# A change to a kernel

A Trainium2 kernel in raw Bass. Each change is traced through the code before it is run; then its result is given, and at the end why.

## The inputs

From the reference program:

~~~python
kernel_name = 'mk_xattn_ffn_d1_seqx_r4_3c2c3c'
~~~

The reference program's inputs, by name, type and shape:

~~~text
x: float32 [16, 256, 256]
ctx_1024: float32 [16, 256, 256]
L0_xattn_ifgate_w: float32 [16, 768]
L0_xattn_ifgate_b: float32 [16]
L0_xattn_outnorm_w: float32 [256]
L0_ffn_w1_w: float32 [1024, 256]
L0_ffn_w1_s: float32 [1024]
L0_ffn_w2_w: float32 [1024, 256]
L0_ffn_w2_s: float32 [1024]
L0_ffn_h1_w: float32 [1024, 1024]
L0_ffn_h1_s: float32 [1024]
L0_ffn_h2_w: float32 [1024, 1024]
L0_ffn_h2_s: float32 [1024]
L0_ffn_w3_w: float32 [256, 1024]
L0_ffn_w3_s: float32 [256]
~~~

## The kernel

This version passes the check below. Parts that the changes do not touch are left out, as marked.

~~~python
from contextlib import ExitStack
import numpy as np
import concourse.bass as bass
from concourse import mybir
ALU = mybir.AluOpType
ACT = mybir.ActivationFunctionType
AX = mybir.AxisListType
F32 = mybir.dt.float32
F32R = mybir.dt.float32r
BF16 = mybir.dt.bfloat16
I32 = mybir.dt.int32
P = 128
BATCH, SEQ, DIM = 16, 256, 256
HEADS, DH = 8, 32
HID = 1024
TILES = SEQ // P
CH = DIM // P
KH = HID // P
ROWGRP = P // DH
DV = DH + 1
CAP = 15.0
SCORE_SCALE = float(1.0 / np.sqrt(DH))
BACKEND_EPS, RMS_EPS, LN_EPS = 5e-05, 1e-06, 1e-05
MASKED = 1e30
RSQRT_SEED = 0x5F3759DF
UNIT = 1024
# ... lines 27 to 31 left out
UNITS = UNIT_W3 + KH * DIM // UNIT
COLS = UNITS * UNIT
LOADS = ((0, 2), (0, 2), (1, 2), (1, 2), (1, 1), (1, 3), (2, 4), (2, 4), (3, 2))
LAYERS = 4
GELU = 4
STAGE = 4
COMPARE = COLS // BATCH
ROW_G, ROW_FLOOR, ROW_CHUNK = 0, 32, 64
ROWS = ROW_CHUNK + HEADS
GATE_COLS = ROW_FLOOR + HEADS
RSQRT_STEPS = 11
NORM_STEPS = TILES + 2 + RSQRT_STEPS
MIX_STEPS = 7 + RSQRT_STEPS
SCAN_STEPS = 6
RESIDUAL_STEPS = 3
LAST_BANKS = (2, 3)
LEAD = 2
def build(nc, x, ctx_tok, ctx_t, gate_w, gate_b, outnorm_w, w_cols, scales, w3_s, out):
    with ExitStack() as stack:
        def sb(name, shape, dt=F32):
            return stack.enter_context(nc.sbuf_tensor(name, shape, dt))
        def sem(name):
            return stack.enter_context(nc.semaphore(name))
        x1_kept = nc.dram_tensor("x1_kept", [BATCH, P, TILES, DIM], F32, kind="Internal").ap()
        m_rows = nc.dram_tensor("m_rows", [HEADS, SEQ], F32, kind="Internal").ap()
        wgt = sb("wgt", [P, COLS], F32R)
        stage = sb("stage", [P, STAGE * UNIT])
# ... lines 59 to 65 left out
        h_f = sb("h_f", [P, 2, SEQ])
        gelu_f = sb("gelu_f", [P, GELU, SEQ])
# ... lines 68 to 73 left out
        gw = sb("gw", [P, 2 * CH, GATE_COLS])
        gb_in = sb("gb_in", [GATE_COLS, 1])
        gb = sb("gb", [GATE_COLS, 1])
        x_in = sb("x_in", [P, TILES, DIM])
        x1 = sb("x1", [P, TILES, DIM])
        x1_ffn = sb("x1_ffn", [P, TILES, DIM])
        x_res = sb("x_res", [P, TILES, DIM])
        y_out = sb("y_out", [P, TILES, DIM])
        ctxT = sb("ctxT", [P, CH, SEQ])
# ... lines 83 to 86 left out
        zT = sb("zT", [P, CH, SEQ])
# ... lines 88 to 90 left out
        m_all = sb("m_all", [P, HEADS, SEQ])
# ... lines 92 to 109 left out
        ps_f = [stack.enter_context(nc.psum_tensor(f"ps_f{n}", [P, 2, SEQ], F32)) for n in range(4)]
        ps_a = [stack.enter_context(nc.psum_tensor(f"ps_a{n}", [P, 512], F32)) for n in range(4)]
        s_alone = sem("s_alone")
        s_gb0 = sem("s_gb0")
        s_cleared = sem("s_cleared")
# ... lines 115 to 118 left out
        s_wgt = [sem(f"s_wgt{n}") for n in range(LAYERS)]
        s_raw = sem("s_raw")
        s_inexact = sem("s_inexact")
        s_inexact_sum = sem("s_inexact_sum")
        s_inexact_all = sem("s_inexact_all")
        s_general = sem("s_general")
        s_unit = [sem(f"s_unit{n}") for n in range(STAGE)]
        s_x1in = sem("s_x1in")
        s_xin = sem("s_xin")
        s_ctxT = sem("s_ctxT")
        s_v = sem("s_v")
        s_norm1 = sem("s_norm1")
        s_z = sem("s_z")
        s_xres = sem("s_xres")
        s_zT = sem("s_zT")
        s_zTe = sem("s_zTe")
        s_gate = sem("s_gate")
        s_gact = sem("s_gact")
        s_scan = sem("s_scan")
        s_mst = sem("s_mst")
        s_mall = sem("s_mall")
        s_decay = sem("s_decay")
        s_decay_early = sem("s_decay_early")
        s_mask = sem("s_mask")
        s_colT = sem("s_colT")
        s_cols = sem("s_cols")
        s_ecols = sem("s_ecols")
        s_floor = sem("s_floor")
        s_exp = sem("s_exp")
        s_qk = sem("s_qk")
        s_smat = sem("s_smat")
# ... lines 150 to 172 left out
        s_gelu = sem("s_gelu")
        s_hi = sem("s_hi")
        s_lo = sem("s_lo")
        s_ymm = sem("s_ymm")
        s_ysc = sem("s_ysc")
        s_y = sem("s_y")
        s_out = sem("s_out")
        def early(j):
            return isinstance(j, int) and j == 1
        def bank(j, n):
            return ps_f[n][:].rearrange("p a t -> p (a t)") if early(j) else ps_a[n][:]
        def normed(j):
            return gelu_f[:, 0:CH] if early(j) else zT[:]
        def x1_ready(j):
            return RESIDUAL_STEPS * (j + 1)
        def reuse(eng, semaphore, value):
            if not (isinstance(value, int) and value == 0):
                eng.wait_ge(semaphore, value)
        ORDER = [u for n in range(N_W1) for u in (UNIT_W1 + n, UNIT_W2 + n)] + list(range(UNIT_H1, UNITS))
        PER_SLOT = [len(range(n, UNITS, STAGE)) for n in range(STAGE)]
        def weights_in(eng, layer):
            eng.wait_ge(s_wgt[layer], 16 * sum(n == layer for n, _ in LOADS))
        def unit_landed(i, u):
            q = ORDER.index(u)
            return s_unit[q % STAGE], 16 * (PER_SLOT[q % STAGE] * i + q // STAGE + 1)
        def if_general(eng, path):
            eng.wait_ge(s_general, 1)
            with eng.If(eng.value_load(general[0:1, 0:1]) != 0):
                with eng.Fori(0, BATCH) as i:
                    path(i)
        block = stack.enter_context(nc.Block())
        def load_x(eng, j):
            reuse(eng, s_xres, j)
            eng.sem_inc(s_alone, 1)
            eng.dma_start(x_in[:], x[bass.ds(j, 1)].rearrange("b p t d -> (b p) t d")).then_inc(s_xin, 16)
        def shift(eng, t):
            part = m_all[:, :, t * P:(t + 1) * P]
            g = cols[:, t, ROW_G:ROW_G + HEADS].rearrange("p (h o) -> p h o", o=1).to_broadcast([P, HEADS, P])
            return eng.tensor_tensor(part, part, g, ALU.subtract)
        def load_ctxT(eng, j):
            reuse(eng, s_qk, j)
            eng.sem_inc(s_alone, 1)
            eng.dma_start(ctxT[:], ctx_t[bass.ds(j, 1)].rearrange("b p c t -> (b p) c t")).then_inc(s_ctxT, 16)
        def load_v(eng, j):
            reuse(eng, s_pv, TILES * j)
            eng.sem_inc(s_alone, 1)
            eng.dma_start(v_aug[:], ctx_tok[bass.ds(j, 1)].rearrange("b p t h d -> (b p) t h d")).then_inc(s_v, 16)
        def spread_max(eng, j):
            eng.wait_ge(s_scan, SCAN_STEPS * j + 3)
            eng.sem_inc(s_alone, 1)
            reuse(eng, s_exp, ROWGRP * j)
            eng.sem_inc(s_alone, 1)
            eng.dma_start(m_rows, m_row[:]).then_inc(s_mst, 16)
            eng.wait_ge(s_mst, 16 * j + 16)
            eng.sem_inc(s_alone, 1)
            eng.dma_start(m_all[:], m_rows.rearrange("(o h) t -> o h t", o=1).to_broadcast([P, HEADS, SEQ])).then_inc(s_mall, 16)
        def keep_x1(eng, j):
            eng.wait_ge(s_resid, x1_ready(j))
            eng.sem_inc(s_alone, 1)
            eng.dma_start(x1_kept[bass.ds(j, 1)].rearrange("b p t d -> (b p) t d"), x1[:]).then_inc(s_x1kept, 16)
        def load_raw(eng, i):
            reuse(eng, s_inexact, i)
            eng.sem_inc(s_alone, 1)
            eng.dma_start(raw, w_cols[:, bass.ds(i * COMPARE, COMPARE)]).then_inc(s_raw, 16)
        @block.sync
        def _(sp):
            load_x(sp, 0)
            sp.dma_start(gw_in[:], gate_w).then_inc(s_const, 16)
            sp.wait_ge(s_gb0, 1)
            sp.dma_start(gb_in[ROW_G:ROW_G + HEADS], gate_b[0]).then_inc(s_const, 16)
            sp.dma_start(gb_in[ROW_FLOOR:ROW_FLOOR + HEADS], gate_b[1]).then_inc(s_const, 16)
            sp.dma_start(gain_b[:], outnorm_w.to_broadcast([P, DIM])).then_inc(s_const, 16)
            load_ctxT(sp, 0)
            load_v(sp, 0)
            sp.dma_start(scl[:], scales).then_inc(s_layer_const, 16)
            sp.dma_start(w3s_b[:], w3_s.to_broadcast([P, DIM])).then_inc(s_layer_const, 16)
            load_x(sp, 1)
            spread_max(sp, 0)
            load_ctxT(sp, 1)
            spread_max(sp, 1)
            load_v(sp, 1)
            load_ctxT(sp, 2)
            load_raw(sp, 0)
            keep_x1(sp, 0)
            load_x(sp, 2)
            load_v(sp, 2)
            with sp.Fori(0, BATCH - LEAD - 1) as i:
                spread_max(sp, i + LEAD)
                keep_x1(sp, i + 1)
                load_x(sp, i + LEAD + 1)
                load_raw(sp, i + 1)
                load_ctxT(sp, i + LEAD + 1)
                load_v(sp, i + LEAD + 1)
            spread_max(sp, BATCH - 1)
            for i in range(BATCH - LEAD - 1, BATCH - 1):
                keep_x1(sp, i + 1)
                load_raw(sp, i + 1)
            sp.wait_ge(s_mst, 16 * BATCH)
            sp.wait_ge(s_x1kept, 16 * BATCH)
            def general_path(i):
# ... lines 273 to 276 left out
                sp.sem_inc(s_alone, 1)
                sp.dma_start(x1[:], x1_kept[bass.ds(i, 1)].rearrange("b p t d -> (b p) t d")).then_inc(s_x1in, 16)
                for q, u in enumerate(ORDER):
                    if q < STAGE:
                        sp.wait_ge(s_ymm, TILES * g)
                    elif q < 2 * STAGE:
                        sp.wait_ge(s_ab, KH * g + (KH // 2 if q < STAGE + 2 else KH))
                    else:
                        sp.wait_ge(s_mm, 2 * KH * g + q - 2 * STAGE + 1)
                    sp.sem_inc(s_alone, 1)
                    sp.dma_start(stage[:, q % STAGE * UNIT:(q % STAGE + 1) * UNIT], w_cols[:, u * UNIT:(u + 1) * UNIT])\
                      .then_inc(s_unit[q % STAGE], 16)
            if_general(sp, general_path)
        @block.gpsimd
        def _(pool):
# ... lines 292 to 294 left out
            pool.wait_ge(s_ident, 2)
            pool.affine_select(out=ident[:], in_=ident[:], compare_op=ALU.not_equal, fill=1.0, base=0,
                               pattern=[[-1, P]], channel_multiplier=1).then_inc(s_ident, 1)
            pool.affine_select(out=head_mask[:], in_=head_mask[:], compare_op=ALU.is_ge, fill=0.0, base=0,
                               pattern=[[0, CH], [-DH, ROWGRP], [0, DV]], channel_multiplier=1).then_inc(s_ident, 1)
            pool.wait_ge(s_ident, 4)
            pool.affine_select(out=head_mask[:], in_=head_mask[:], compare_op=ALU.is_ge, fill=0.0, base=DH - 1,
                               pattern=[[0, CH], [DH, ROWGRP], [0, DV]], channel_multiplier=-1).then_inc(s_ident, 1)
            def mask_future(j, t):
                part = m_all[:, :, t * P:(t + 1) * P]
                pool.affine_select(out=part, in_=part, compare_op=ALU.is_ge, fill=MASKED, base=0,
                                   pattern=[[0, HEADS], [1, P]], channel_multiplier=-1).then_inc(s_mask, 1)
            def mask_decay(j):
                for t in range(TILES):
                    pool.wait_ge(s_decay_early, TILES * j + t + 1)
                    mask_future(j, t)
            def decay_exponents(j):
                pool.wait_ge(s_mall, 16 * j + 16)
                pool.sem_inc(s_alone, 1)
                pool.wait_ge(s_cols, j + 1)
                pool.sem_inc(s_alone, 1)
                for t in range(TILES):
                    shift(pool, t).then_inc(s_decay, 1)
                    pool.wait_ge(s_decay, TILES * (j - LEAD) + t + 1)
                    pool.sem_inc(s_alone, 1)
                    mask_future(j, t)
            def weigh_keys(j):
                pool.wait_ge(s_ecols, j + 1)
                pool.wait_ge(s_v, 16 * j + 16)
                reuse(pool, s_st, j)
                w = e_cols[:, 0, 1, :].rearrange("p (h o) -> p h o", o=1).to_broadcast([P, HEADS, DH])
                pool.tensor_tensor(k_wt[:], v_aug[:, 0, :, 0:DH], w, ALU.mult).then_inc(s_kwt, 1)
            def keep_tokens(j):
                pool.wait_ge(s_z, j + 1)
                reuse(pool, s_resid, x1_ready(j - 1) if not isinstance(j, int) or j else 0)
                pool.sem_inc(s_alone, 1)
                pool.tensor_copy(x_res[:], x_in[:]).then_inc(s_xres, 1)
            def residual(j):
                pool.wait_ge(s_mix, MIX_STEPS * (j + 1))
                rr = rms[:, 3].rearrange("p (h o) -> p h o", o=1).to_broadcast([P, TILES * HEADS, DH])
                pool.tensor_tensor(h_att[:], h_att[:], rr, ALU.mult).then_inc(s_resid, 1)
                pool.wait_ge(s_resid, RESIDUAL_STEPS * j + 1)
                for t in range(TILES):
                    h = h_att[:, t * HEADS:(t + 1) * HEADS].rearrange("p h d -> p (h d)")
                    last = pool.tensor_tensor(h, h, gain_b[:], ALU.mult)
                last.then_inc(s_resid, 1)
                pool.wait_ge(s_resid, RESIDUAL_STEPS * j + 2)
                reuse(pool, s_x1f, j)
                pool.sem_inc(s_alone, 1)
                reuse(pool, s_x1kept, 16 * j)
                pool.sem_inc(s_alone, 1)
                pool.tensor_tensor(x1[:].rearrange("p t d -> p (t d)"), h_att[:].rearrange("p h d -> p (h d)"),
                                   x_res[:].rearrange("p t d -> p (t d)"), ALU.add).then_inc(s_resid, 1)
            def keep_residual(i):
                pool.sem_inc(s_alone, 1)
                pool.tensor_copy(x1_ffn[:], x1[:]).then_inc(s_x1f, 1)
            def store(i, b):
                pool.wait_ge(s_y, TILES * i + TILES)
                pool.sem_inc(s_alone, 1)
                pool.dma_start(out[bass.ds(b, 1)].rearrange("b p t d -> (b p) t d"), y_out[:]).then_inc(s_out, 16)
                pool.wait_ge(s_out, 16 * i + 16)
                pool.sem_inc(s_alone, 1)
            def batch(i, ahead, start):
                pool.wait_ge(s_resid, x1_ready(i))
                keep_residual(i)
                if ahead:
                    residual(i + 1)
                if start:
                    keep_tokens(i + LEAD)
                    decay_exponents(i + LEAD)
                    weigh_keys(i + LEAD)
                store(i, i)
            pool.memset(ones[:], 1.0).then_inc(s_ident, 1)
            def load_weights(loads):
                for n in loads:
                    layer, units = LOADS[n]
                    start = sum(u for _, u in LOADS[:n]) * UNIT
                    part = slice(start, start + units * UNIT)
                    pool.dma_start(wgt[:, part], w_cols[:, part]).then_inc(s_wgt[layer], 16)
            load_weights((0, 1))
            keep_tokens(0)
            load_weights((2, 3))
            pool.wait_ge(s_mall, 16)
            load_weights((4,))
            mask_decay(0)
            load_weights((5,))
            weigh_keys(0)
            pool.wait_ge(s_mall, 32)
            load_weights((6,))
            mask_decay(1)
# ... lines 385 to 393 left out
            def general_path(i):
                pool.wait_ge(s_x1in, 16 * i + 16)
                keep_residual(BATCH + i)
                store(BATCH + i, i)
            if_general(pool, general_path)
        @block.scalar
        def _(act):
            def take_zT(j):
                act.wait_ge(s_zT, j + 1)
                act.activation(normed(j).rearrange("p c t -> p (c t)"), bank(j, 0), ACT.Copy).then_inc(s_zTe, 1)
            def soft_cap(j):
                act.wait_ge(s_gate, j + 1)
                act.activation(rows[ROW_G:ROW_G + HEADS], bank(j, 1)[ROW_G:ROW_G + HEADS, 0:SEQ], ACT.Tanh,
                               bias=gb[ROW_G:ROW_G + HEADS], scale=1.0 / CAP).then_inc(s_gact, 1)
                act.activation(f_row[:], bank(j, 1)[ROW_FLOOR:ROW_FLOOR + HEADS, 0:SEQ], ACT.Tanh,
                               bias=gb[ROW_FLOOR:ROW_FLOOR + HEADS], scale=1.0 / CAP).then_inc(s_gact, 1)
            def softplus(j):
                act.preload_act_table_set("natural_log_exp_and_others")
                act.wait_ge(s_gact, 4 * j + 2)
                act.activation(f_row[:], f_row[:], ACT.Exp, scale=-CAP).then_inc(s_gact, 1)
                act.wait_ge(s_gact, 4 * j + 3)
                act.activation(f_row[:], f_row[:], ACT.Ln, bias=1.0).then_inc(s_gact, 1)
            def take_cols(j):
                act.wait_ge(s_colT, j + 1)
                act.activation(cols[:].rearrange("p t r -> p (t r)"), bank(j, 1)[:, 0:TILES * ROWS], ACT.Copy).then_inc(s_cols, 1)
            def decay(j):
                act.wait_ge(s_cols, j + 1)
                reuse(act, s_num, j)
                for k, r0 in enumerate((ROW_FLOOR, ROW_CHUNK)):
                    last = act.activation(e_cols[:, :, k, :], cols[:, :, r0:r0 + HEADS], ACT.Exp)
                last.then_inc(s_ecols, 1)
                act.wait_ge(s_mask, TILES * (j + 1))
                reuse(act, s_pv, TILES * j)
                for r in range(ROWGRP):
                    d = m_all[:, r:HEADS:ROWGRP, :].rearrange("p c (t q) -> p t c q", q=P)
                    act.activation(smat[:, r], d, ACT.Exp, scale=-1.0).then_inc(s_exp, 1)
            def take_near(j):
                act.wait_ge(s_pv, TILES * j + 1)
                act.activation(num[:, 0].rearrange("p h d -> p (h d)"), bank(j, 0)[:, 0:HEADS * DV], ACT.Copy).then_inc(s_near, 1)
            def take_z2T(j):
                act.wait_ge(s_z2T, j + 1)
                act.activation(z2_hi[:].rearrange("p c t -> p (c t)"), ps_a[0][:], ACT.Copy).then_inc(s_z2hi, 1)
            def silu(i, m):
                act.wait_ge(s_ab, KH * i + m + 1)
                act.activation(silu_a[:, m % 2], ps_f[m % 4][:, 0], ACT.Silu, scale=scl[:, 0, m:m + 1]).then_inc(s_silu, 1)
            def hi_1(i, m):
                act.wait_ge(s_hf, KH * i + m + 1)
                act.activation(h_hi[0][:, m], h_f[:, m % 2], ACT.Copy).then_inc(s_hi1, 1)
            def gelu(i, layer, m):
                n = 2 * KH * i + KH * layer + m
                act.wait_ge(s_mm, n + 1)
                if not (layer == 0 and m < GELU):
                    act.wait_ge(s_lo, n - GELU + 1)
                act.activation(gelu_f[:, m % GELU], ps_f[m % 4][:, 0], ACT.Gelu,
                               scale=scl[:, 2 + layer, m:m + 1]).then_inc(s_gelu, 1)
                act.wait_ge(s_gelu, n + 1)
                act.activation(h_hi[1 - layer][:, m], gelu_f[:, m % GELU], ACT.Copy).then_inc(s_hi, 1)
            def batch(i, ahead, start):
                j = i + LEAD
                for m in range(KH):
                    silu(i, m)
                    if m >= 1:
                        hi_1(i, m - 1)
                    if start and m == 4:
                        take_zT(j)
                hi_1(i, KH - 1)
                if start:
                    soft_cap(j)
                    softplus(j)
                for m in range(KH):
                    gelu(i, 0, m)
                    if start and m == 5:
                        take_cols(j)
                if ahead:
                    take_z2T(i + 1)
                for m in range(KH):
                    gelu(i, 1, m)
                    if start and m == 2:
                        decay(j)
                    if start and m == 6:
                        take_near(j)
            act.preload_act_table_set("exp_and_others")
            act.wait_ge(s_ready, 1)
            take_zT(0)
            soft_cap(0)
            softplus(0)
            take_cols(0)
            take_zT(1)
            decay(0)
            soft_cap(1)
            softplus(1)
            take_near(0)
            take_cols(1)
            decay(1)
            take_near(1)
            take_z2T(0)
            act.wait_ge(s_layer_const, 32)
            with act.Fori(0, BATCH - LEAD) as i:
                batch(i, True, True)
            batch(BATCH - 2, True, False)
            batch(BATCH - 1, False, False)
            def general_path(i):
                take_z2T(BATCH + i)
                batch(BATCH + i, False, False)
            if_general(act, general_path)
        @block.vector
        def _(dve):
            count = {}
            def link(chain, base, ins):
                count[chain] = count.get(chain, 0) + 1
                ins.then_inc(chain, 1)
                dve.wait_ge(chain, base + count[chain])
            def rsqrt(chain, base, work, n):
                v, half, prod, y = (work[:, k, 0:n] for k in range(4))
                link(chain, base, dve.tensor_scalar(half.bitcast(I32), v.bitcast(I32), 1, None, ALU.logical_shift_right))
                link(chain, base, dve.tensor_scalar(y.bitcast(I32), half.bitcast(I32), -1.0, float(RSQRT_SEED), ALU.mult, ALU.add))
                for _ in range(3):
                    link(chain, base, dve.tensor_tensor(prod, y, y, ALU.mult))
                    link(chain, base, dve.scalar_tensor_tensor(prod, prod, -0.5, v, ALU.mult, ALU.mult))
                    link(chain, base, dve.scalar_tensor_tensor(y, prod, 1.5, y, ALU.add, ALU.mult))
            def norm_stats(chain, j, src):
                base = NORM_STEPS * j
                count[chain] = 0
                for t in range(TILES):
                    link(chain, base, dve.bn_stats(stats[:, t], src[:, t]))
                dve.sem_inc(s_alone, 1)
                for t in range(TILES):
                    last = dve.bn_aggr(mv[:, t], stats[:, t])
                link(chain, base, last)
                link(chain, base, dve.tensor_scalar(nw[:, 0, 0:TILES], mv[:, :, 1], LN_EPS, None, ALU.add))
            def norm_rsqrt(chain, j):
                rsqrt(chain, NORM_STEPS * j, nw, TILES)
                assert count[chain] == NORM_STEPS
            def norm_apply(j, src, dst, done):
                for t in range(TILES):
                    last = dve.tensor_scalar(dst[:, t], src[:, t], mv[:, t, 0:1], nw[:, 3, t:t + 1], ALU.subtract, ALU.mult)
                last.then_inc(done, 1)
                dve.wait_ge(done, j + 1)
            def norm_1_stats(j):
                dve.wait_ge(s_xin, 16 * j + 16)
                norm_stats(s_norm1, j, x_in)
            def norm_1_apply(j):
                reuse(dve, s_zT, j)
                norm_apply(j, x_in, z, s_z)
            def norm_2_stats(j):
                dve.wait_ge(s_resid, x1_ready(j))
                norm_stats(s_norm2, j, x1)
            def norm_2_apply(j):
                reuse(dve, s_z2T, j)
                norm_apply(j, x1, z2, s_z2)
            def norm_1(j):
                norm_1_stats(j)
                norm_rsqrt(s_norm1, j)
                norm_1_apply(j)
            def norm_2(j):
                norm_2_stats(j)
                norm_rsqrt(s_norm2, j)
                norm_2_apply(j)
            def scans(j):
                dve.wait_ge(s_gact, 4 * j + 4)
                n = SCAN_STEPS * j
                dve.tensor_tensor_scan(f_row[:], f_row[:], f_row[:], 0.0, ALU.add, ALU.max).then_inc(s_scan, 1)
                dve.wait_ge(s_scan, n + 1)
                g = rows[ROW_G:ROW_G + HEADS]
                dve.scalar_tensor_tensor(g, g, CAP, f_row[:], ALU.mult, ALU.add).then_inc(s_scan, 1)
                dve.wait_ge(s_scan, n + 2)
                reuse(dve, s_mst, 16 * j)
                dve.tensor_tensor_scan(m_row[:], g, g, -MASKED, ALU.max, ALU.max).then_inc(s_scan, 1)
                dve.wait_ge(s_scan, n + 3)
                c = m_row[:, P - 1:P]
                dve.tensor_tensor(rows[ROW_FLOOR:ROW_FLOOR + HEADS], f_row[:], m_row[:], ALU.subtract).then_inc(s_scan, 1)
                dve.tensor_scalar(rows[ROW_CHUNK:ROW_CHUNK + HEADS, 0:P], g[:, 0:P], c, None, ALU.subtract).then_inc(s_scan, 1)
                dve.tensor_scalar(rows[ROW_CHUNK:ROW_CHUNK + HEADS, P:SEQ], m_row[:, P:SEQ], -1.0, c, ALU.mult, ALU.add)\
                   .then_inc(s_scan, 1)
            def decay_shift(j):
                dve.wait_ge(s_mall, 16 * j + 16)
                dve.wait_ge(s_cols, j + 1)
                for t in range(TILES):
                    shift(dve, t).then_inc(s_decay_early, 1)
            def weigh_scores(j, groups):
                if 0 in groups:
                    dve.wait_ge(s_ecols, j + 1)
                    dve.tensor_scalar(floor[:], e_cols[:, :, 0, :], BACKEND_EPS, None, ALU.add).then_inc(s_floor, 1)
                    dve.wait_ge(s_qk, j + 1)
                for r in groups:
                    dve.wait_ge(s_exp, ROWGRP * j + r + 1)
                    s = smat[:, r].rearrange("p t c q -> p (t c q)")
                    dve.scalar_tensor_tensor(s, bank(j, r), SCORE_SCALE, s, ALU.mult, ALU.mult).then_inc(s_smat, 1)
            def take_state(j):
                dve.wait_ge(s_st, j + 1)
                dve.tensor_tensor(state[:], bank(j, 2)[:, 0:CH * ROWGRP * DV],
                                  head_mask[:].rearrange("p c h d -> p (c h d)"), ALU.mult).then_inc(s_state, 1)
            def take_far(j):
                dve.wait_ge(s_farmm, j + 1)
                u = e_cols[:, 1, 1, :].rearrange("p (h o) -> p h o", o=1).to_broadcast([P, HEADS, DV])
                dve.tensor_tensor(far[:], bank(j, 3)[:, 0:HEADS * DV].rearrange("p (h d) -> p h d", d=DV), u, ALU.mult)\
                   .then_inc(s_far, 1)
                dve.wait_ge(s_far, j + 1)
                dve.tensor_tensor(num[:, 1], bank(j, 1)[:, 0:HEADS * DV].rearrange("p (h d) -> p h d", d=DV), far[:], ALU.add)\
                   .then_inc(s_num, 1)
            def mix_divide(j):
                count[s_mix] = 0
                base = MIX_STEPS * j
                n = num[:].rearrange("p t h d -> p (t h) d")
                total = n[:, :, DH]
                dve.wait_ge(s_near, j + 1)
                dve.wait_ge(s_num, j + 1)
                dve.wait_ge(s_floor, j + 1)
                link(s_mix, base, dve.scalar_tensor_tensor(den[:, 0], total, -1.0, total, ALU.mult, ALU.max))
                link(s_mix, base, dve.scalar_tensor_tensor(den[:, 0], den[:, 0], BACKEND_EPS,
                                                           floor[:].rearrange("p t h -> p (t h)"), ALU.add, ALU.max))
                link(s_mix, base, dve.reciprocal(den[:, 1], den[:, 0]))
                per_head = den[:, 1].rearrange("p (h o) -> p h o", o=1).to_broadcast([P, TILES * HEADS, DH])
                link(s_mix, base, dve.tensor_tensor(h_att[:], n[:, :, 0:DH], per_head, ALU.mult))
            def mix_square(j):
                base = MIX_STEPS * j
                link(s_mix, base, dve.tensor_tensor(h_sq[:], h_att[:], h_att[:], ALU.mult))
                link(s_mix, base, dve.tensor_reduce(rms[:, 2], h_sq[:], AX.X, ALU.add))
                link(s_mix, base, dve.tensor_scalar(rms[:, 0], rms[:, 2], 1.0 / DH, RMS_EPS, ALU.mult, ALU.add))
            def mix_rsqrt(j):
                rsqrt(s_mix, MIX_STEPS * j, rms, TILES * HEADS)
                assert count[s_mix] == MIX_STEPS
            def take_z2T(j):
                dve.wait_ge(s_z2hi, j + 1)
                dve.tensor_tensor(z2_lo[:].rearrange("p c t -> p (c t)"), ps_a[0][:],
                                  z2_hi[:].rearrange("p c t -> p (c t)").bitcast(F32), ALU.subtract).then_inc(s_z2lo, 1)
            def swiglu(i, m):
                n = KH * i + m
                dve.wait_ge(s_silu, n + 1)
                if m >= 2:
                    dve.wait_ge(s_lo1, n - 1)
                dve.scalar_tensor_tensor(h_f[:, m % 2], ps_f[m % 4][:, 1], scl[:, 1, m:m + 1], silu_a[:, m % 2],
                                         ALU.mult, ALU.mult).then_inc(s_hf, 1)
            def lo_1(i, m):
                dve.wait_ge(s_hi1, KH * i + m + 1)
                dve.tensor_tensor(h_lo[0][:, m], h_f[:, m % 2], h_hi[0][:, m].bitcast(F32), ALU.subtract).then_inc(s_lo1, 1)
            def lo(i, layer, m):
                dve.wait_ge(s_hi, 2 * KH * i + KH * layer + m + 1)
                dve.tensor_tensor(h_lo[1 - layer][:, m], gelu_f[:, m % GELU], h_hi[1 - layer][:, m].bitcast(F32),
                                  ALU.subtract).then_inc(s_lo, 1)
            def finish(i):
                dve.wait_ge(s_x1f, i + 1)
                for t in range(TILES):
                    dve.wait_ge(s_ymm, TILES * i + t + 1)
                    dve.tensor_tensor(y_out[:, t], ps_f[LAST_BANKS[t]][:, 0], w3s_b[:], ALU.mult).then_inc(s_ysc, 1)
                for t in range(TILES):
                    dve.wait_ge(s_ysc, TILES * (i + 1) + t + 1)
                    dve.tensor_tensor(y_out[:, t], y_out[:, t], x1_ffn[:, t], ALU.add).then_inc(s_y, 1)
            def compare(i):
                for layer in range(LAYERS):
                    weights_in(dve, layer)
                dve.wait_ge(s_raw, 16 * i + 16)
                dve.sem_inc(s_alone, 1)
                dve.scalar_tensor_tensor(marks, raw, 1.0, wgt[:, bass.ds(i * COMPARE, COMPARE)].bitcast(F32),
                                         ALU.mult, ALU.not_equal, accum_out=inexact[:, bass.ds(i, 1)]).then_inc(s_inexact, 1)
                dve.wait_ge(s_inexact, i + 1)
            def decide():
                dve.tensor_reduce(inexact_sum[:], inexact[:], AX.X, ALU.add).then_inc(s_inexact_sum, 1)
                dve.wait_ge(s_inexact_all, 1)
                dve.tensor_scalar(general[:], ps_a[0][0:1, 0:1], 0.0, None, ALU.is_gt).then_inc(s_general, 1)
            def batch(i, ahead, start, more, check=True, last=False):
                j = i + LEAD
                for m in range(KH):
                    swiglu(i, m)
                    if m >= 1:
                        lo_1(i, m - 1)
                lo_1(i, KH - 1)
                if ahead:
                    mix_divide(i + 1)
                    mix_square(i + 1)
                    mix_rsqrt(i + 1)
                for m in range(KH):
                    lo(i, 0, m)
                    if start and m == 0:
                        scans(j)
                    if ahead and m == 4:
                        norm_2_stats(i + 1)
                    if ahead and m == 5:
                        norm_rsqrt(s_norm2, i + 1)
                    if ahead and m == 6:
                        norm_2_apply(i + 1)
                if ahead:
                    take_z2T(i + 1)
                for m in range(KH):
                    lo(i, 1, m)
                    if check and m == 0:
                        compare(i)
                    if last and m == 1:
                        decide()
                    if more and m == 2:
                        norm_1_stats(j + 1)
                    if start and m in (3, 4):
                        weigh_scores(j, range(2 * (m - 3), 2 * (m - 2)))
                    if more and m == 5:
                        norm_rsqrt(s_norm1, j + 1)
                    if more and m == 6:
                        norm_1_apply(j + 1)
                    if start and m == 7:
                        take_state(j)
                        take_far(j)
                finish(i)
            dve.sem_inc(s_ysc, TILES)
            dve.memset(rows[:], 0.0).then_inc(s_cleared, 1)
            dve.memset(gw[:], 0.0).then_inc(s_cleared, 1)
            dve.wait_ge(s_cleared, 2)
            dve.wait_ge(s_ident, 6)
            norm_1_stats(0)
            norm_rsqrt(s_norm1, 0)
            norm_1_apply(0)
            dve.wait_ge(s_const, 16 * 4)
            for k, r0 in enumerate((ROW_G, ROW_FLOOR)):
                w = gw_in[:, :, k * HEADS:(k + 1) * HEADS]
                dve.tensor_copy(gw[:, 0:CH, r0:r0 + HEADS], w[:, 0:CH])
                dve.tensor_tensor(gw[:, CH:2 * CH, r0:r0 + HEADS], w[:, CH:2 * CH], w[:, 2 * CH:3 * CH], ALU.add)
            dve.tensor_scalar(gb[:], gb_in[:], 1.0 / CAP, None, ALU.mult)
            dve.tensor_scalar(gain_b[:], gain_b[:], 1.0, None, ALU.add).then_inc(s_ready, 1)
            dve.wait_ge(s_ready, 1)
            norm_1_stats(1)
            norm_rsqrt(s_norm1, 1)
            scans(0)
            norm_1_apply(1)
            decay_shift(0)
            weigh_scores(0, range(ROWGRP))
            take_state(0)
            scans(1)
            take_far(0)
            mix_divide(0)
            decay_shift(1)
            mix_square(0)
            mix_rsqrt(0)
            weigh_scores(1, range(ROWGRP))
            take_state(1)
            norm_2(0)
            take_far(1)
            take_z2T(0)
            norm_1(2)
            dve.wait_ge(s_layer_const, 32)
            with dve.Fori(0, BATCH - LEAD - 1) as i:
                batch(i, True, True, True)
            batch(BATCH - LEAD - 1, True, True, False)
            batch(BATCH - 2, True, False, False)
            batch(BATCH - 1, False, False, False, last=True)
            def general_path(i):
                g = BATCH + i
                dve.wait_ge(s_x1in, 16 * i + 16)
                norm_stats(s_norm2, g, x1)
                norm_rsqrt(s_norm2, g)
                norm_2_apply(g)
                take_z2T(g)
                batch(g, False, False, False, check=False)
            if_general(dve, general_path)
        @block.tensor
        def _(pe):
            def turn(src, to, done):
                for c in range(CH):
                    for t in range(TILES):
                        col = c * SEQ + t * P
                        last = pe.transpose(to[:, col:col + P], src[:, t, c * P:(c + 1) * P], ident[:])
                last.then_inc(done, 1)
            def turn_z(j):
                pe.wait_ge(s_z, j + 1)
                if not early(j):
                    reuse(pe, s_near, j)
                turn(z, bank(j, 0), s_zT)
            def turn_z2(j):
                pe.wait_ge(s_z2, j + 1)
                turn(z2, ps_a[0][:], s_z2T)
            def gates(j):
                pe.wait_ge(s_zTe, j + 1)
                pe.wait_ge(s_ctxT, 16 * j + 16)
                if not early(j):
                    reuse(pe, s_num, j)
                for c in range(CH):
                    pe.matmul(bank(j, 1)[0:GATE_COLS, 0:SEQ], gw[:, CH + c], ctxT[:, c], start=(c == 0), stop=False)
                for c in range(CH):
                    last = pe.matmul(bank(j, 1)[0:GATE_COLS, 0:SEQ], gw[:, c], normed(j)[:, c], start=False, stop=(c == CH - 1))
                last.then_inc(s_gate, 1)
            def turn_rows(j):
                pe.wait_ge(s_scan, SCAN_STEPS * j + SCAN_STEPS)
                for t in range(TILES):
                    last = pe.transpose(bank(j, 1)[:, t * ROWS:(t + 1) * ROWS], rows[:, t * P:(t + 1) * P], ident[0:ROWS, 0:ROWS])
                last.then_inc(s_colT, 1)
            def scores(j):
                pe.wait_ge(s_cols, j + 1)
                if not early(j):
                    reuse(pe, s_z2lo, j)
                for t in range(TILES):
                    for c in range(CH):
                        for r in range(ROWGRP):
                            d = slice(r * DH, (r + 1) * DH)
                            col = (t * CH + c) * P
                            last = pe.matmul(bank(j, r)[:, col:col + P], ctxT[d, c, t * P:(t + 1) * P],
                                             normed(j)[d, c, t * P:(t + 1) * P], start=True, stop=True)
                last.then_inc(s_qk, 1)
            def make_state(j):
                pe.wait_ge(s_kwt, j + 1)
                pe.wait_ge(s_smat, ROWGRP * j + 3)
                for c in range(CH):
                    h = slice(c * ROWGRP, (c + 1) * ROWGRP)
                    last = pe.matmul(bank(j, 2)[:, c * ROWGRP * DV:(c + 1) * ROWGRP * DV], k_wt[:, h, :], v_aug[:, 0, h, :],
                                     start=True, stop=True)
                last.then_inc(s_st, 1)
            def values(j, tiles):
                pe.wait_ge(s_smat, ROWGRP * j + ROWGRP)
                pe.wait_ge(s_v, 16 * j + 16)
                for t in tiles:
                    for h in range(HEADS):
                        last = pe.matmul(bank(j, t)[:, h * DV:(h + 1) * DV], smat[:, h % ROWGRP, t, h // ROWGRP, :],
                                         v_aug[:, t, h, :], start=True, stop=True)
                    last.then_inc(s_pv, 1)
            def read_state(j):
                pe.wait_ge(s_state, j + 1)
                for c in range(CH):
                    part = slice(c * ROWGRP * DV, (c + 1) * ROWGRP * DV)
                    last = pe.matmul(bank(j, 3)[:, part], normed(j)[:, c, P:SEQ], state[:, part], start=True, stop=True)
                last.then_inc(s_farmm, 1)
            def columns(u, col, width, as_is):
                if as_is:
                    slot = ORDER.index(u) % STAGE
                    return stage[:, slot * UNIT + col:slot * UNIT + col + width]
                return wgt[:, u * UNIT + col:u * UNIT + col + width]
            def moving(a, as_is):
                return a.bitcast(F32) if as_is else a
# ... lines 817 to 861 left out
            def project(i, as_is):
                per = UNIT // DIM
                def part(t, ks):
                    for k in ks:
                        if as_is and k % per == 0:
# ... lines 867 to 875 left out
                for t in range(TILES):
                    part(t, range(KH - 1, KH)).then_inc(s_ymm, 1)
            def count_inexact():
                pe.wait_ge(s_inexact_sum, 1)
                pe.matmul(ps_a[0][0:1, 0:1], inexact_sum[:], ones[:], start=True, stop=True).then_inc(s_inexact_all, 1)
            def batch(i, ahead, start, as_is=False, last=False):
                j = i + LEAD
                weights_in(pe, 0)
                pe.wait_ge(s_z2lo, i + 1)
                for m in range(KH):
                    swiglu(i, m, as_is)
                    if start and m == 2:
                        turn_z(j)
                if start:
                    gates(j)
                def after_2(m):
                    if start and m == 4:
                        turn_rows(j)
                def after_3(m):
                    if ahead and m == -1:
                        turn_z2(i + 1)
                    if start and m == 2:
                        scores(j)
                    if last and m == 3:
                        count_inexact()
                    if start and m == 6:
                        make_state(j)
                        values(j, (0,))
                    if start and m == 7:
                        values(j, (1,))
                        read_state(j)
                weights_in(pe, 1)
                hidden_layer(i, 0, as_is, after_2)
                weights_in(pe, 2)
                hidden_layer(i, 1, as_is, after_3)
                weights_in(pe, 3)
                project(i, as_is)
            def attend(j):
                make_state(j)
                values(j, range(TILES))
                read_state(j)
            pe.wait_ge(s_ident, 6)
            pe.wait_ge(s_cleared, 2)
            turn_z(0)
            pe.wait_ge(s_ready, 1)
            gates(0)
            turn_rows(0)
            scores(0)
            turn_z(1)
            gates(1)
            attend(0)
            turn_rows(1)
            scores(1)
            attend(1)
            turn_z2(0)
            with pe.Fori(0, BATCH - LEAD) as i:
                batch(i, True, True)
            batch(BATCH - 2, True, False)
            batch(BATCH - 1, False, False, last=True)
            def general_path(i):
                turn_z2(BATCH + i)
                batch(BATCH + i, False, False, as_is=True)
            if_general(pe, general_path)
def kernel(x, ctx_1024, L0_xattn_ifgate_w, L0_xattn_ifgate_b, L0_xattn_outnorm_w, L0_ffn_w1_w, L0_ffn_w1_s, L0_ffn_w2_w,
# ... lines 940 to 942 left out
    def tok(a):
        return np.ascontiguousarray(np.asarray(a).reshape(BATCH, TILES, P, DIM).transpose(0, 2, 1, 3))
# ... lines 945 to 947 left out
    ctx_t = np.ascontiguousarray(ctx.reshape(BATCH, SEQ, CH, P).transpose(0, 3, 2, 1))
    def up(w):
        return np.asarray(w).reshape(N_W1, KH // N_W1, P, CH, P).transpose(0, 4, 1, 3, 2).reshape(N_W1, P, UNIT)
    def square(w):
        return np.asarray(w).reshape(KH, P, KH, P).transpose(0, 3, 2, 1).reshape(KH, P, UNIT)
    def down(w):
        n = KH * DIM // UNIT
        return np.asarray(w).reshape(DIM, n, KH // n, P).transpose(1, 3, 2, 0).reshape(n, P, UNIT)
# ... lines 956 to 968 left out
    args = {n: nc.dram_tensor(n, a.shape, F32, kind="ExternalInput").ap() for n, a in arrays.items()}
    out = nc.dram_tensor("out", (BATCH, P, TILES, DIM), F32, kind="ExternalOutput").ap()
# ... lines 971 to 974 left out
~~~

## The check

Each version is built for the chip and then run in the instruction-level simulator with its race detector on. The run must end, and the outputs must be finite and agree with the reference within bounds. A version can fail by a data race, a semaphore race, a deadlock, NaN or inf, wrong values, a read of memory that it has not written, or a refusal by the build. The simulator fills memory that was never written with NaN and refuses most reads of bytes that still belong to an earlier tile. The race detector takes semaphore waits and drains, with what follows from them, as order. Queue order serves between TensorE's matmuls and transposes, except in the row-tile case below; on another engine it does not order a compute instruction's write after an earlier compute instruction's read, whatever the distance. It also counts as data races, when nothing orders them, two engines on one PSUM bank and 32-partition quadrant, reads included; two matmuls from different row tiles of one tiling mode into one bank and quadrant; and two Pool instructions in which different Q7 cores both read or both write the same 16 partitions, the cores being counted from each operand's start partition. A wait on an engine's compute instruction covers its earlier compute instructions. Most reads of SBUF or PSUM bytes last written under another tensor's name are refused, padding included.

## Change 1, to the kernel above

~~~diff
--- before.py
+++ after.py
@@ -125,7 +125,9 @@
         s_unit = [sem(f"s_unit{n}") for n in range(STAGE)]
         s_x1in = sem("s_x1in")
         s_xin = sem("s_xin")
+        s_xin_early = sem("s_xin_early")
         s_ctxT = sem("s_ctxT")
+        s_ctxT_early = sem("s_ctxT_early")
         s_v = sem("s_v")
         s_norm1 = sem("s_norm1")
         s_z = sem("s_z")
@@ -179,10 +181,16 @@
         s_out = sem("s_out")
         def early(j):
             return isinstance(j, int) and j == 1
+        def tokens(j):
+            return y_out[:] if early(j) else x_in[:]
+        def keys(j):
+            return h_f[:] if early(j) else ctxT[:]
+        def normed(j):
+            return gelu_f[:, 0:CH] if early(j) else zT[:]
+        def maxima(j):
+            return stage[:, 0:HEADS * SEQ].rearrange("p (h t) -> p h t", h=HEADS) if early(j) else m_all[:]
         def bank(j, n):
             return ps_f[n][:].rearrange("p a t -> p (a t)") if early(j) else ps_a[n][:]
-        def normed(j):
-            return gelu_f[:, 0:CH] if early(j) else zT[:]
         def x1_ready(j):
             return RESIDUAL_STEPS * (j + 1)
         def reuse(eng, semaphore, value):
@@ -201,18 +209,24 @@
                 with eng.Fori(0, BATCH) as i:
                     path(i)
         block = stack.enter_context(nc.Block())
+        def landed(j, semaphore, its_own):
+            return (its_own, 16) if early(j) else (semaphore, 16 if isinstance(j, int) and j == 0 else 16 * j)
+        def last_in_place(j):
+            return j if not isinstance(j, int) or j > LEAD else (0, 0, 1)[j]
         def load_x(eng, j):
-            reuse(eng, s_xres, j)
+            reuse(eng, s_xres, last_in_place(j))
             eng.sem_inc(s_alone, 1)
-            eng.dma_start(x_in[:], x[bass.ds(j, 1)].rearrange("b p t d -> (b p) t d")).then_inc(s_xin, 16)
-        def shift(eng, t):
-            part = m_all[:, :, t * P:(t + 1) * P]
+            eng.dma_start(tokens(j), x[bass.ds(j, 1)].rearrange("b p t d -> (b p) t d"))\
+               .then_inc(landed(j, s_xin, s_xin_early)[0], 16)
+        def shift(eng, j, t):
+            part = maxima(j)[:, :, t * P:(t + 1) * P]
             g = cols[:, t, ROW_G:ROW_G + HEADS].rearrange("p (h o) -> p h o", o=1).to_broadcast([P, HEADS, P])
             return eng.tensor_tensor(part, part, g, ALU.subtract)
         def load_ctxT(eng, j):
-            reuse(eng, s_qk, j)
+            reuse(eng, s_qk, last_in_place(j))
             eng.sem_inc(s_alone, 1)
-            eng.dma_start(ctxT[:], ctx_t[bass.ds(j, 1)].rearrange("b p c t -> (b p) c t")).then_inc(s_ctxT, 16)
+            eng.dma_start(keys(j), ctx_t[bass.ds(j, 1)].rearrange("b p c t -> (b p) c t"))\
+               .then_inc(landed(j, s_ctxT, s_ctxT_early)[0], 16)
         def load_v(eng, j):
             reuse(eng, s_pv, TILES * j)
             eng.sem_inc(s_alone, 1)
@@ -220,12 +234,14 @@
         def spread_max(eng, j):
             eng.wait_ge(s_scan, SCAN_STEPS * j + 3)
             eng.sem_inc(s_alone, 1)
-            reuse(eng, s_exp, ROWGRP * j)
+            reuse(eng, s_exp, ROWGRP * last_in_place(j))
+            eng.sem_inc(s_alone, 1)
+            reuse(eng, s_mall, 16 * j)
             eng.sem_inc(s_alone, 1)
             eng.dma_start(m_rows, m_row[:]).then_inc(s_mst, 16)
             eng.wait_ge(s_mst, 16 * j + 16)
             eng.sem_inc(s_alone, 1)
-            eng.dma_start(m_all[:], m_rows.rearrange("(o h) t -> o h t", o=1).to_broadcast([P, HEADS, SEQ])).then_inc(s_mall, 16)
+            eng.dma_start(maxima(j), m_rows.rearrange("(o h) t -> o h t", o=1).to_broadcast([P, HEADS, SEQ])).then_inc(s_mall, 16)
         def keep_x1(eng, j):
             eng.wait_ge(s_resid, x1_ready(j))
             eng.sem_inc(s_alone, 1)
@@ -243,18 +259,19 @@
             sp.dma_start(gb_in[ROW_FLOOR:ROW_FLOOR + HEADS], gate_b[1]).then_inc(s_const, 16)
             sp.dma_start(gain_b[:], outnorm_w.to_broadcast([P, DIM])).then_inc(s_const, 16)
             load_ctxT(sp, 0)
+            load_x(sp, 1)
+            load_ctxT(sp, 1)
             load_v(sp, 0)
             sp.dma_start(scl[:], scales).then_inc(s_layer_const, 16)
             sp.dma_start(w3s_b[:], w3_s.to_broadcast([P, DIM])).then_inc(s_layer_const, 16)
-            load_x(sp, 1)
+            load_x(sp, 2)
             spread_max(sp, 0)
-            load_ctxT(sp, 1)
             spread_max(sp, 1)
             load_v(sp, 1)
             load_ctxT(sp, 2)
+            sp.wait_ge(s_exp, ROWGRP * LEAD)
             load_raw(sp, 0)
             keep_x1(sp, 0)
-            load_x(sp, 2)
             load_v(sp, 2)
             with sp.Fori(0, BATCH - LEAD - 1) as i:
                 spread_max(sp, i + LEAD)
@@ -301,7 +318,7 @@
             pool.affine_select(out=head_mask[:], in_=head_mask[:], compare_op=ALU.is_ge, fill=0.0, base=DH - 1,
                                pattern=[[0, CH], [DH, ROWGRP], [0, DV]], channel_multiplier=-1).then_inc(s_ident, 1)
             def mask_future(j, t):
-                part = m_all[:, :, t * P:(t + 1) * P]
+                part = maxima(j)[:, :, t * P:(t + 1) * P]
                 pool.affine_select(out=part, in_=part, compare_op=ALU.is_ge, fill=MASKED, base=0,
                                    pattern=[[0, HEADS], [1, P]], channel_multiplier=-1).then_inc(s_mask, 1)
             def mask_decay(j):
@@ -314,7 +331,7 @@
                 pool.wait_ge(s_cols, j + 1)
                 pool.sem_inc(s_alone, 1)
                 for t in range(TILES):
-                    shift(pool, t).then_inc(s_decay, 1)
+                    shift(pool, j, t).then_inc(s_decay, 1)
                     pool.wait_ge(s_decay, TILES * (j - LEAD) + t + 1)
                     pool.sem_inc(s_alone, 1)
                     mask_future(j, t)
@@ -328,7 +345,7 @@
                 pool.wait_ge(s_z, j + 1)
                 reuse(pool, s_resid, x1_ready(j - 1) if not isinstance(j, int) or j else 0)
                 pool.sem_inc(s_alone, 1)
-                pool.tensor_copy(x_res[:], x_in[:]).then_inc(s_xres, 1)
+                pool.tensor_copy(x_res[:], tokens(j)).then_inc(s_xres, 1)
             def residual(j):
                 pool.wait_ge(s_mix, MIX_STEPS * (j + 1))
                 rr = rms[:, 3].rearrange("p (h o) -> p h o", o=1).to_broadcast([P, TILES * HEADS, DH])
@@ -425,7 +442,7 @@
                 act.wait_ge(s_mask, TILES * (j + 1))
                 reuse(act, s_pv, TILES * j)
                 for r in range(ROWGRP):
-                    d = m_all[:, r:HEADS:ROWGRP, :].rearrange("p c (t q) -> p t c q", q=P)
+                    d = maxima(j)[:, r:HEADS:ROWGRP, :].rearrange("p c (t q) -> p t c q", q=P)
                     act.activation(smat[:, r], d, ACT.Exp, scale=-1.0).then_inc(s_exp, 1)
             def take_near(j):
                 act.wait_ge(s_pv, TILES * j + 1)
@@ -479,11 +496,11 @@
             softplus(0)
             take_cols(0)
             take_zT(1)
-            decay(0)
             soft_cap(1)
             softplus(1)
+            decay(0)
+            take_cols(1)
             take_near(0)
-            take_cols(1)
             decay(1)
             take_near(1)
             take_z2T(0)
@@ -530,11 +547,11 @@
                 last.then_inc(done, 1)
                 dve.wait_ge(done, j + 1)
             def norm_1_stats(j):
-                dve.wait_ge(s_xin, 16 * j + 16)
-                norm_stats(s_norm1, j, x_in)
+                dve.wait_ge(*landed(j, s_xin, s_xin_early))
+                norm_stats(s_norm1, j, tokens(j))
             def norm_1_apply(j):
                 reuse(dve, s_zT, j)
-                norm_apply(j, x_in, z, s_z)
+                norm_apply(j, tokens(j), z, s_z)
             def norm_2_stats(j):
                 dve.wait_ge(s_resid, x1_ready(j))
                 norm_stats(s_norm2, j, x1)
@@ -569,7 +586,7 @@
                 dve.wait_ge(s_mall, 16 * j + 16)
                 dve.wait_ge(s_cols, j + 1)
                 for t in range(TILES):
-                    shift(dve, t).then_inc(s_decay_early, 1)
+                    shift(dve, j, t).then_inc(s_decay_early, 1)
             def weigh_scores(j, groups):
                 if 0 in groups:
                     dve.wait_ge(s_ecols, j + 1)
@@ -688,8 +705,9 @@
                         norm_rsqrt(s_norm1, j + 1)
                     if more and m == 6:
                         norm_1_apply(j + 1)
+                    if start and m == 6:
+                        take_state(j)
                     if start and m == 7:
-                        take_state(j)
                         take_far(j)
                 finish(i)
             dve.sem_inc(s_ysc, TILES)
@@ -708,17 +726,16 @@
             dve.tensor_scalar(gb[:], gb_in[:], 1.0 / CAP, None, ALU.mult)
             dve.tensor_scalar(gain_b[:], gain_b[:], 1.0, None, ALU.add).then_inc(s_ready, 1)
             dve.wait_ge(s_ready, 1)
-            norm_1_stats(1)
-            norm_rsqrt(s_norm1, 1)
+            norm_1(1)
             scans(0)
-            norm_1_apply(1)
+            norm_1(2)
+            scans(1)
             decay_shift(0)
             weigh_scores(0, range(ROWGRP))
             take_state(0)
-            scans(1)
+            decay_shift(1)
             take_far(0)
             mix_divide(0)
-            decay_shift(1)
             mix_square(0)
             mix_rsqrt(0)
             weigh_scores(1, range(ROWGRP))
@@ -726,7 +743,6 @@
             norm_2(0)
             take_far(1)
             take_z2T(0)
-            norm_1(2)
             dve.wait_ge(s_layer_const, 32)
             with dve.Fori(0, BATCH - LEAD - 1) as i:
                 batch(i, True, True, True)
@@ -760,11 +776,11 @@
                 turn(z2, ps_a[0][:], s_z2T)
             def gates(j):
                 pe.wait_ge(s_zTe, j + 1)
-                pe.wait_ge(s_ctxT, 16 * j + 16)
+                pe.wait_ge(*landed(j, s_ctxT, s_ctxT_early))
                 if not early(j):
                     reuse(pe, s_num, j)
                 for c in range(CH):
-                    pe.matmul(bank(j, 1)[0:GATE_COLS, 0:SEQ], gw[:, CH + c], ctxT[:, c], start=(c == 0), stop=False)
+                    pe.matmul(bank(j, 1)[0:GATE_COLS, 0:SEQ], gw[:, CH + c], keys(j)[:, c], start=(c == 0), stop=False)
                 for c in range(CH):
                     last = pe.matmul(bank(j, 1)[0:GATE_COLS, 0:SEQ], gw[:, c], normed(j)[:, c], start=False, stop=(c == CH - 1))
                 last.then_inc(s_gate, 1)
@@ -782,7 +798,7 @@
                         for r in range(ROWGRP):
                             d = slice(r * DH, (r + 1) * DH)
                             col = (t * CH + c) * P
-                            last = pe.matmul(bank(j, r)[:, col:col + P], ctxT[d, c, t * P:(t + 1) * P],
+                            last = pe.matmul(bank(j, r)[:, col:col + P], keys(j)[d, c, t * P:(t + 1) * P],
                                              normed(j)[d, c, t * P:(t + 1) * P], start=True, stop=True)
                 last.then_inc(s_qk, 1)
             def make_state(j):
@@ -919,10 +935,10 @@
             turn_z(0)
             pe.wait_ge(s_ready, 1)
             gates(0)
+            turn_z(1)
             turn_rows(0)
+            gates(1)
             scores(0)
-            turn_z(1)
-            gates(1)
             attend(0)
             turn_rows(1)
             scores(1)
~~~

### Trace

1. Hunks in order.
 - New semaphores `s_xin_early` and `s_ctxT_early`.
 - New selectors: batch 1 uses `y_out` for tokens, `h_f` for keys, `stage[:, 0:2048]` for maxima. `normed` only moves.
 - `landed`, `last_in_place`; `load_x`, `load_ctxT` use them; `shift` uses `maxima(j)`.
 - `spread_max`: s_exp threshold altered, new wait on `s_mall`, destination `maxima(j)`.
 - SP prologue: `load_x(1)` and `load_ctxT(1)` early, `load_x(2)` before `spread_max(0)`, new `s_exp` wait before `load_raw(0)`.
 - Pool: `mask_future`, `decay_exponents`, `keep_tokens` use the selectors.
 - ACT: `decay` reads `maxima(j)`; `decay(0)` follows `softplus(1)`, `take_cols(1)` precedes `take_near(0)`.
 - DVE: selectors in norm 1, `take_state` at m == 6, prologue reordered with `norm_1(2)` and `scans(1)` early.
 - PE: selectors; `turn_z(1)` and `gates(1)` moved before `scores(0)`.

2. Shapes. `y_out` is [P, TILES, DIM], like `x_in`. `h_f` is [P, 2, SEQ] and CH = 2, like `ctxT`. HEADS*SEQ = 2048 columns of `stage`, which has 4096, viewed as [P, 8, 256] like `m_all`. All are F32 in SBUF and start at partition 0. `maxima(1)[:, r:HEADS:ROWGRP, :]` picks heads r and r+4, as before. `keys(j)[d, c, ...]` has the form already used on `normed(j)`. The operands are legal.

3. Do the semaphore totals match? s_xin receives batches 0, 2, 3, ...: totals 16, 32, 48. `landed` gives 16 for j=0, 32 for j=2, 48 for j=3 (register), 240 for j=15. Fifteen loads make 240. s_ctxT has the same arithmetic: gates(2) in trip i=0 waits 32, gates(15) waits 240. Batch 1 has its own semaphores, one DMA each, wait 16. Could the second load's increments help fill the first wait? `load_x(2)` waits `s_xres` >= 1, which follows Pool's s_z wait and thus DVE's s_xin wait. `load_ctxT(2)` waits s_qk >= 1, after gates(0) on PE. The danger the Trainium skill names in "DMA: Bandwidth & Descriptors", two in-flight DMAs filling one count, does not arise.

4. Is `x_in` overwritten too early? `load_x(2)` waits `keep_tokens(0)`, which itself waited s_z >= 1, that is after `norm_apply(0)`. `load_x(3)` waits s_xres >= 3, so Pool has copied batch 2, after s_z >= 3. Closed.

5. `y_out` in batch 1. Written first by `load_x(1)`, read by DVE after `s_xin_early` 16, read by Pool in `keep_tokens(1)`. The next writer is DVE `finish(0)`, which first waits `s_x1f` >= 1 from `keep_residual(0)`. The call `keep_tokens(1)` stands in the omitted Pool lines; the Pool loop begins at `keep_tokens(i + LEAD)`, batch 2, and the old `load_x(2)` needed s_xres >= 2 before its loop, so it lies in the prologue, before `keep_residual(0)`. A wait on the later Pool instruction covers it.

6. `h_f` in batch 1. PE reads it in gates(1) after `s_ctxT_early` and in scores(1). DVE's first write is `swiglu(0, 0)`; `weigh_scores(1)` waited s_qk >= 2 earlier on DVE. The later `gelu_f` uses are unchanged.

7. `stage` in batch 1. DMA writes after s_mst 32; DVE shifts after s_mall 32; Pool masks after s_decay_early 3 and 4; ACT reads after s_mask 4 and raises s_exp to 8. The definition of `raw` is omitted. If it lies in `stage`, does `load_raw(0)` overwrite the maxima? `sp.wait_ge(s_exp, ROWGRP * LEAD)` is a wait for 8, so every reader is finished.

8. `m_rows` and `m_row`. spread_max(1) no longer waits for decay(0). The DMA that reads `m_rows` for batch 0 is finished at s_mall 16, which `reuse(eng, s_mall, 16 * j)` awaits. scans(1) overwrites `m_row` after s_mst 16. For spread_max(2), j is a register, so s_exp >= 8 and s_mall >= 32; for j=15 they are 60 and 240. SP's wait s_scan >= 3 may pass with scans(1) already counting, but increment 3 always comes first on DVE, whose chain waits on it, and increment 7 changes no meaning.

9. PE and ACT prologue. PE: turn_z(0), gates(0), turn_z(1) with s_z 2, turn_rows(0) with s_scan 6, gates(1) with s_zTe 2, scores(0) with s_cols 1. DVE supplies s_z 2 in `norm_1(1)` before scans(0), needing only s_zT 1. ACT: take_cols(0) after s_colT 1, take_zT(1), soft_cap(1) after s_gate 2, softplus(1), decay(0). DVE `norm_1(2)` needs s_xin 32 and s_zT 2; SP issues `load_x(2)` after s_xres 1 and before spread_max(0). Every source precedes its consumer.

10. Does soft_cap(1), now ahead of decay(0), damage `rows` or `f_row`? take_cols(0) waited s_colT 1, which follows turn_rows(0), which waited s_scan 6. The readers are finished. scans(1) waits s_gact 8, which follows the same point, so writing the floor and chunk rows is ordered too.

11. The middle chain. decay_shift(0) needs s_mall 16 and s_cols 1. decay(0) gets s_mask 2, DVE makes s_smat 4, PE attend(0) runs with take_state(0) from DVE, then turn_rows(1) with s_scan 12, ACT take_cols(1), DVE decay_shift(1) with s_cols 2 and s_mall 32. take_far(0) then raises s_num, which decay(1) awaits. Pool passes weigh_keys(0) through s_ecols 1, issued by decay(0) before its mask wait. No cycle is found.

12. `cols` is overwritten by take_cols(1) with decay(0) reads on the same ACT queue. Queue order alone would not serve. decay(0) raises s_ecols; DVE weigh_scores(0) waits it, then s_smat, PE, s_colT 2, ACT. That also covers decay_shift(0). `e_cols` in decay(1) waits s_num 1, after take_far(0), whose s_farmm follows make_state(0) and s_kwt 1, covering Pool.

13. PSUM. Batch 0 uses ps_a, batch 1 ps_f. turn_rows(1) writes ps_f1 after soft_cap(1) read it (s_gact 8, s_scan 12). scores(0) finds ps_a0 drained (s_zTe) and ps_a1 drained (s_cols 1). scores(1) waits s_cols 2, after take_cols(1) read ps_f1. take_near(0) reads ps_a0 while DVE reads ps_a1 or ps_a3, different banks.

14. Shared norm scratch. norm_1(2) sits between chained DVE operations; `norm_apply` waits on its own done count before norm_2(0) rewrites `stats`, `mv`, `nw`. `z` for batch 2 is written after s_zT 2 and stays until turn_z(2). `floor` is rewritten by weigh_scores(1) only after mix_divide(0), whose steps are chained.

15. take_state at m == 6. It waits s_st from after_3(6); hidden_layer is omitted. Can PE need anything later from DVE? lo(i,1,7) needs ACT gelu 7, which follows ACT take_near at m == 6, waiting s_pv from values(j,(0,)), issued after make_state. So PE already reached make_state without DVE's m == 7 work. s_smat 4j+3 and 4j+4 were produced at m == 4. `state` was last read by read_state(j-1), covered by s_farmm in take_far(j-1). ps_a2 is read while PE writes ps_a0 or ps_a3.

16. Weighing. No printed line yields a fault. The riskiest new access is batch 1's maxima in `stage` against `load_raw(0)`, closed by `sp.wait_ge(s_exp, ROWGRP * LEAD)`; next is `m_rows` reuse, closed by the `s_mall` wait. Residual doubt lies in omitted aliases of `stage` and the omitted Pool prologue. The forecast is a pass.

Verdict before the run: it passes the check (chance of passing: 87 in 100).

### Result

The version passed the check.

## Why change 1 passed

A near version failed with a semaphore race:

~~~text
SemaphoreRace: DVE (I-1206) waits for semaphore $121 s_xin >= 16, which can be met by SP (I-53) (incremented it to 16) and also by SP (I-62) (incremented it to 32): on hardware the wait may pass after either.
~~~

From that version to this one:

~~~diff
--- before.py
+++ after.py
@@ -126,5 +126,7 @@
         s_x1in = sem("s_x1in")
         s_xin = sem("s_xin")
+        s_xin_early = sem("s_xin_early")
         s_ctxT = sem("s_ctxT")
+        s_ctxT_early = sem("s_ctxT_early")
         s_v = sem("s_v")
         s_norm1 = sem("s_norm1")
@@ -208,4 +210,6 @@
                     path(i)
         block = stack.enter_context(nc.Block())
+        def landed(j, semaphore, its_own):
+            return (its_own, 16) if early(j) else (semaphore, 16 if isinstance(j, int) and j == 0 else 16 * j)
         def last_in_place(j):
             return j if not isinstance(j, int) or j > LEAD else (0, 0, 1)[j]
@@ -213,5 +217,6 @@
             reuse(eng, s_xres, last_in_place(j))
             eng.sem_inc(s_alone, 1)
-            eng.dma_start(tokens(j), x[bass.ds(j, 1)].rearrange("b p t d -> (b p) t d")).then_inc(s_xin, 16)
+            eng.dma_start(tokens(j), x[bass.ds(j, 1)].rearrange("b p t d -> (b p) t d"))\
+               .then_inc(landed(j, s_xin, s_xin_early)[0], 16)
         def shift(eng, j, t):
             part = maxima(j)[:, :, t * P:(t + 1) * P]
@@ -221,5 +226,6 @@
             reuse(eng, s_qk, last_in_place(j))
             eng.sem_inc(s_alone, 1)
-            eng.dma_start(keys(j), ctx_t[bass.ds(j, 1)].rearrange("b p c t -> (b p) c t")).then_inc(s_ctxT, 16)
+            eng.dma_start(keys(j), ctx_t[bass.ds(j, 1)].rearrange("b p c t -> (b p) c t"))\
+               .then_inc(landed(j, s_ctxT, s_ctxT_early)[0], 16)
         def load_v(eng, j):
             reuse(eng, s_pv, TILES * j)
@@ -542,5 +548,5 @@
                 dve.wait_ge(done, j + 1)
             def norm_1_stats(j):
-                dve.wait_ge(s_xin, 16 * j + 16)
+                dve.wait_ge(*landed(j, s_xin, s_xin_early))
                 norm_stats(s_norm1, j, tokens(j))
             def norm_1_apply(j):
@@ -771,5 +777,5 @@
             def gates(j):
                 pe.wait_ge(s_zTe, j + 1)
-                pe.wait_ge(s_ctxT, 16 * j + 16)
+                pe.wait_ge(*landed(j, s_ctxT, s_ctxT_early))
                 if not early(j):
                     reuse(pe, s_num, j)
~~~

This change lets `load_x(sp, 1)` start with no wait of its own on `s_xres`, since `last_in_place(1)` is 0. Loads 0 and 1 can then be in flight together. If both raised `s_xin`, the first wait could be met by increments of either.

The near version did that. SP (I-53), likely `load_x(sp, 0)`, and SP (I-62), likely `load_x(sp, 1)`, both added to `s_xin`. DVE's `s_xin >= 16` could be met by either, which the message reports as the race.

The rule comes from the message. The Trainium skill's "DMA: Bandwidth & Descriptors" says the same of the chip: two DMAs in flight on one semaphore let a later one's engine completions fill the count; its advice is one semaphore per in-flight slot.

Here `landed` sends batch 1 to `s_xin_early`, waited at 16. `s_xin` gets batches 0, 2, 3 and so on, and batch 2 waits for 32. `load_x(2)` waits `s_xres >= 1`, which follows `s_z >= 1` and DVE's first `s_xin` wait. `s_ctxT_early` does the same for `s_ctxT`, whose batch 2 load waits `s_qk >= 1`.

In the kernel before the change, `reuse(eng, s_xres, j)` and `reuse(eng, s_qk, j)` kept loads 0 and 1 apart.

The trace in hindsight. The forecast was right. Step 3 decided it, by counting both semaphores and ordering batch 2's load behind batch 0's wait.

Step 9 is false in "needing only s_zT 1": `norm_1(1)` also waits `s_xin_early >= 16`, met by `load_x(1)`.

Step 15 is false in "ps_a2 is read while PE writes ps_a0 or ps_a3": `read_state` waits `s_state`, so `ps_a3` comes after; PE can be writing `ps_a0` or `ps_a1`, still other banks.

Steps 5, 7 and 15 touched left-out lines: Pool's prologue, `raw`, and `hidden_layer`. The pass settles those doubts for the simulator only.

To carry over. When a change removes the wait that kept two DMA loads of one stream apart, check that they do not share a semaphore on which a wait takes the count of one load alone, unless another wait still orders them, recount every later threshold on the split semaphores, and find the wait that orders the next load behind the first load's increments or behind its consumer's wait for them.
